# A change to a kernel

A Trainium2 kernel in Tile. Each change is traced through the code before it is run; then its result is given, and at the end why.

## The inputs

From the reference program:

~~~python
kernel_name = 'mk_conv_seq_d2_conv_nhwc512_17ea09'
~~~

The reference program's inputs, by name, type and shape:

~~~text
x: float32 [8, 32, 32, 512]
L0_conv_gn_scale: float32 [512]
L0_conv_gn_bias: float32 [512]
L0_conv_w_qkv: float32 [512, 1536]
L0_conv_b_qkv: float32 [1536]
L0_conv_w_out: float32 [512, 512]
L0_conv_b_out: float32 [512]
L1_conv_ln_g: float32 [512]
L1_conv_ln_b: float32 [512]
L1_conv_wq: float32 [512, 512]
L1_conv_bq: float32 [512]
L1_conv_wv: float32 [512, 512]
L1_conv_bv: float32 [512]
L1_conv_dw_w: float32 [512, 1, 7, 7]
L1_conv_dw_b: float32 [512]
L1_conv_pw_w: float32 [2, 512, 1, 1]
L1_conv_mq_w: float32 [512, 512]
L1_conv_mq_b: float32 [512]
L1_conv_mk_w: float32 [512, 512]
L1_conv_mk_b: float32 [512]
L1_conv_mv_w: float32 [512, 512]
L1_conv_mv_b: float32 [512]
L1_conv_mo_w: float32 [512, 512]
L1_conv_mo_b: float32 [512]
L1_conv_mlp_w: float32 [512, 512]
L1_conv_mlp_b: float32 [512]
~~~

## The kernel

This version passes the check below. Parts that the changes do not touch are left out, as marked.

~~~python
from contextlib import ExitStack
import concourse.bass as bass
import concourse.tile as tile
from concourse import mybir
from concourse.bass import ds, ts
from concourse.masks import make_identity
from concourse._compat import with_exitstack
F32 = mybir.dt.float32
I32 = mybir.dt.int32
AF = mybir.ActivationFunctionType
ALU = mybir.AluOpType
AX = mybir.AxisListType
PSUM = bass.MemoryType.PSUM
DRAM = bass.MemoryType.DRAM
P = 128
B = 8
H = W = 32
S = H * W
C = 512
NC = C // P
NT = S // P
QB = 512
NQB = S // QB
NQT = QB // P
NH = 8
HD = 64
NHP = NH // 2
GRP = 16
G = 16
NS = G * G
KS = 7
SQ = 32
NSQ = P // SQ
PADS = 2
EARLY = 6
PADW = W + 6
PADH = H + 5
class InOrder:
    class Engine:
        def __init__(self, tc, engine):
            self.tc, self.engine = tc, engine
        def __getattr__(self, name):
            op = getattr(self.engine, name)
            def issue(*args, **kwargs):
                return self.tc.keep_in_program_order(op(*args, **kwargs))
            return issue
    def __init__(self, tc):
        self.nc = tc.nc
        for name in ("tensor", "vector", "scalar", "gpsimd", "sync"):
            setattr(self, name, InOrder.Engine(tc, getattr(tc.nc, name)))
    def __getattr__(self, name):
        return getattr(self.nc, name)
class Attention:
    @staticmethod
    def by_blocks(keys):
        return keys.rearrange("p (j q s) -> p s j q", s=NSQ, q=SQ)
    def __init__(self, nc, ident, ps_mm, ps_sc, ps_av, work, dram=None):
        self.nc, self.ident, self.work, self.dram = nc, ident, work, dram
        self.ps_mm, self.ps_sc, self.ps_av = ps_mm, ps_sc, ps_av
        self.av = self.sums = None
    def scores(self, u):
        nc, n = self.nc, u["tiles"]
        nk = 2 * QB // n
        if u["at"] == 0:
            self.sums = self.work.tile([P, NQT, 2], F32, tag="sums", name="sums", bufs=3)
        u["sums"] = self.sums
        sc = [self.ps_sc.tile([P, 2 * QB], F32, tag="sc", name="sc") for _ in range(2)]
# ... lines 68 to 79 left out
        nmax = [self.work.tile([P, NQT], F32, tag="nmax", name="nmax", bufs=6) for _ in range(2)]
# ... lines 81 to 85 left out
        for h in range(2):
            e = self.work.tile([P, 2 * QB], F32, tag="e", name="e", bufs=2)
# ... lines 88 to 94 left out
    def moved(self, u, h):
        nc, shape = self.nc, [P, NSQ, NS // P, NQT, SQ]
        sq = self.work.tile(shape, F32, tag="sq", name="sq", bufs=2)
        nc.vector.transpose(
            sq.rearrange("p s j i q -> p i (s j) q"),
            u["e"][h].rearrange("p (i b q) -> p i b q", i=NQT, q=SQ),
        )
        there = self.dram.tile([P, NSQ, NS // P * QB // NSQ], F32, tag="sq_d", name="sq_d", bufs=4)
        nc.sync.dma_start(there, sq.rearrange("p s j i q -> p s (j i q)"))
        u["et", h] = self.work.tile(shape, F32, tag="et", name="et", bufs=2)
        nc.sync.dma_start(
            u["et", h].rearrange("p r j i q -> p r (j i q)"),
            there.rearrange("(r k) s x -> (k s) r x", r=NSQ),
        )
    def product(self, u):
        self.av = self.ps_av.tile([P, QB], F32, tag="av", name="av")
        av = self.av.rearrange("p (i r q) -> p r i q", i=NQT, q=SQ)
        nkt = NS // P
        for j in range(nkt):
            for h in range(2):
                self.nc.tensor.matmul(
                    av[ds(h * HD, HD)],
                    lhsT=u["v"](j, h),
                    rhs=u["et", h][:, :, j],
                    start=(j == 0),
                    stop=(j == nkt - 1),
                )
    def share(self, sums):
        nc = self.nc
        rs = self.work.tile([P, NQT, 2], F32, tag="rs2", name="rs2", bufs=2)
        nc.vector.reciprocal(rs, sums)
        self.rep = self.work.tile([P, QB], F32, tag="rep", name="rep", bufs=1)
        nc.vector.tensor_copy(
            self.rep.rearrange("p (n d) -> p n d", d=HD),
            rs.rearrange("p i h -> p (i h)").unsqueeze(2).to_broadcast([P, 2 * NQT, HD]),
        )
    def turn(self):
        nc = self.nc
        ps = self.ps_mm.tile([P, QB], F32, tag="mm", name="mm")
        for i in range(NQT):
            nc.tensor.transpose(ps[:, ts(i, P)], self.rep[:, ts(i, P)], self.ident)
        self.inv = self.work.tile([P, QB], F32, tag="inv", name="inv", bufs=1)
        nc.scalar.copy(self.inv, ps)
    def scale(self, out):
        self.nc.vector.tensor_tensor(out, self.av, self.inv, ALU.mult)
class MovedAttention(Attention):
    def push(self, before, after, **u):
# ... lines 142 to 144 left out
        if n == 0:
            self.sq = self.work.tile([P, 2, NSQ, NT, 2, SQ], F32, tag="sq", name="sq")
# ... lines 147 to 154 left out
    def moved(self):
        et = self.work.tile([P, 2, NSQ, NT, 2, SQ], F32, tag="et", name="et")
        for s in range(NSQ):
            for r in range(NSQ):
                self.nc.sync.dma_start(
                    et[ds(s, SQ, NSQ), :, r].rearrange("p h j n q -> p h (j n q)"),
                    self.sq[ts(r, SQ), :, s].rearrange("p h j n q -> p h (j n q)"),
                )
        return et
    def part(self, et, v, half, first):
        if half == 0 and first:
            self.av = self.ps_av.tile([P, QB], F32, tag="av", name="av")
# ... lines 167 to 207 left out
):
# ... lines 209 to 211 left out
    const = ctx.enter_context(tc.tile_pool(name="const", bufs=1))
    dram = ctx.enter_context(tc.tile_pool(name="dram", bufs=1, space=DRAM))
    ps_mm = ctx.enter_context(tc.tile_pool(name="ps_mm", bufs=3, space=PSUM))
    ps_sc = ctx.enter_context(tc.tile_pool(name="ps_sc", bufs=2, space=PSUM))
    ps_av = ctx.enter_context(tc.tile_pool(name="ps_av", bufs=1, space=PSUM))
    ident = const.tile([P, P], F32, tag="ident", name="ident")
    make_identity(nc, ident)
    minus_half = const.tile([P, NC], F32, tag="minus_half", name="minus_half")
    nc.gpsimd.memset(minus_half, -0.5)
    mid = [dram.tile([S, C], F32, tag=f"mid{b}", name=f"mid{b}") for b in range(B)]
    hat_d = [dram.tile([P, NT, C], F32, tag=f"hat{b}", name=f"hat_d{b}") for b in range(B)]
    def mm_tile():
        return ps_mm.tile([P, QB], F32, tag="mm", name="mm")
    def by_chunk(w):
        return w.rearrange("(c p) o -> p c o", p=P)
    def load_w(pool, w, name):
        t = pool.tile([P, NC, w.shape[1]], F32, tag=name, name=name)
        nc.sync.dma_start(t, by_chunk(w))
        return t
    def load_cols(pool, v, name):
        t = pool.tile([P, v.shape[0] // P], F32, tag=name, name=name)
        with nc.allow_non_contiguous_dma(reason="a vector onto partitions"):
            nc.sync.dma_start(t, v.rearrange("(c p) -> p c", p=P))
        return t
    def load_row(pool, v, name):
        t = pool.tile([P, C], F32, tag=name, name=name)
        nc.sync.dma_start(t, v.partition_broadcast(P))
        return t
    def add_cols(dst, w, vec, on_scalar=False):
        n = dst.shape[1]
        ps = mm_tile()
# ... lines 243 to 257 left out
    def add_row(pool, dst, w, vec):
        rep = pool.tile([P, NC, P], F32, tag="rep", name="rep_w", bufs=1)
        nc.vector.tensor_copy(rep, vec.unsqueeze(2).to_broadcast([P, NC, P]))
        ps = mm_tile()
        for c in range(NC):
            nc.tensor.matmul(
                ps, lhsT=rep[:, c, :], rhs=w[:, c, :], start=(c == 0), stop=(c == NC - 1)
            )
        nc.vector.tensor_tensor(dst, ps, dst, ALU.add)
    def rstd(dst, var, eps):
        nc.vector.tensor_scalar(dst, var, eps, None, ALU.add)
        nc.gpsimd.tensor_tensor(dst, dst, minus_half[:, 0 : dst.shape[1]], ALU.pow)
    def project(lhsT, rhs):
        ps = mm_tile()
        out = ps[:, 0 : rhs(0).shape[-1]]
        for c in range(NC):
            nc.tensor.matmul(out, lhsT=lhsT(c), rhs=rhs(c), start=(c == 0), stop=(c == NC - 1))
        return out
    due = []
    def at(place, step):
        due.append((place, len(due), step))
    def run_due(until):
        now = sorted(x for x in due if x[0] < until)
        due[:] = [x for x in due if x[0] >= until]
        for x in now:
            x[2]()
    o_d = [dram.tile([P, NC, NS], F32, tag=f"o{b}", name=f"o_d{b}") for b in range(B)]
    def conv_pad(pad, ps, bq_row, half):
        nc.vector.tensor_tensor(
            pad[:, ds(3 + half * (H // 2), H // 2), ds(3, W)],
            ps.rearrange("p (i j) -> p i j", j=W),
            bq_row.rearrange("p (i j) -> p i j", j=W),
            ALU.add,
        )
    def conv_tap(acc, pad, dww, cb, i, first, part=None):
        u, v = divmod(i, KS)
        tap = dww[:, cb, i : i + 1]
        src = pad[:, ds(u, G, 2), ds(v, G, 2)]
        acc = acc.rearrange("p (i j) -> p i j", j=G)
        if part is not None:
            to = acc if first else part.rearrange("p (i j) -> p i j", j=G)
            nc.scalar.activation(to, src, AF.Copy, scale=tap)
            if not first:
                nc.gpsimd.tensor_tensor(acc, to, acc, ALU.add)
        elif first:
            nc.vector.tensor_scalar(acc, src, tap, None, ALU.mult)
        else:
            nc.vector.scalar_tensor_tensor(acc, src, tap, acc, ALU.mult, ALU.add)
    with ExitStack() as l0:
        wp = l0.enter_context(tc.tile_pool(name="w0", bufs=1))
        work = l0.enter_context(tc.tile_pool(name="work0", bufs=2))
        nc = InOrder(tc)
        NX = 2
        NX_T = 3
        xs = {}
        def load_x(b, t):
            if b < B:
                xs[b, t] = work.tile([P, C], F32, tag="x", name="x", bufs=NX)
                nc.gpsimd.dma_start(xs[b, t], x_tok[b][ts(t, P), :])
        x2 = work.tile([P, NC, QB], F32, tag="xT", name="x2", bufs=NX_T)
        for t in range(NQT):
            xs[0, t] = work.tile([P, C], F32, tag="attT", name="x0", bufs=NQB * NHP)
# ... lines 320 to 322 left out
        wqkv = wp.tile([P, NC, 3 * C], F32, tag="wqkv", name="wqkv")
# ... lines 324 to 330 left out
        def load_weight(w):
            room_w["w"] = work.tile([P, NC, C], F32, tag="w", name="w", bufs=1)
            nc.gpsimd.dma_start(room_w["w"], by_chunk(w))
# ... lines 334 to 337 left out
        gmat = wp.tile([P, P], F32, tag="gmat", name="gmat")
# ... lines 339 to 349 left out
        att = MovedAttention(nc, ident, ps_mm, ps_sc, ps_av, work)
        xTs, qkv = {}, {}
        def norm_steps(b, start, places):
            room = {}
            def turn(t):
                blk, i = divmod(t, NQT)
                if i == 0:
                    xTs[b, blk] = work.tile([P, NC, QB], F32, tag="xT", name="xT", bufs=NX_T)
                if t == 0:
                    room["stats"] = work.tile([P, NC, NT // 2, 6], F32, tag="stats", name="stats", bufs=1)
# ... lines 360 to 367 left out
            def two_tiles(i):
                blk, half = divmod(i, NQT // 2)
                for c in range(NC):
                    nc.vector.bn_stats(
                        room["stats"][:, c, i, :], xTs[b, blk][:, c, ts(half, 2 * P)]
                    )
            def gather():
                mv = room["mv"] = work.tile([P, NC, 2], F32, tag="mv", name="mv")
                stats = room["stats"]
                for c in range(NC):
                    nc.vector.bn_aggr(mv[:, c, :], stats[:, c, :, :].rearrange("p s f -> p (s f)"))
            def means():
                mv = room["mv"]
                ps = mm_tile()
                nc.tensor.matmul(ps[:, 0:NC], lhsT=gmat, rhs=mv[:, :, 0], start=True, stop=True)
                mu = room["mu"] = work.tile([P, NC], F32, tag="mu", name="mu")
                nc.vector.tensor_copy(mu, ps[:, 0:NC])
                dev = room["dev"] = work.tile([P, NC], F32, tag="dev", name="dev")
                nc.vector.tensor_tensor(dev, mv[:, :, 0], mu, ALU.subtract)
                nc.vector.tensor_tensor(dev, dev, dev, ALU.mult)
                nc.vector.tensor_tensor(dev, dev, mv[:, :, 1], ALU.add)
            def deviations():
                ps = mm_tile()
                nc.tensor.matmul(ps[:, 0:NC], lhsT=gmat, rhs=room["dev"], start=True, stop=True)
                room["rs"] = work.tile([P, NC], F32, tag="rs", name="rs")
                rstd(room["rs"], ps[:, 0:NC], 1e-6)
                nc.vector.tensor_tensor(room["rs"], room["rs"], gsc, ALU.mult)
                room["add"] = work.tile([P, NC], F32, tag="nadd", name="nadd")
                nc.vector.tensor_tensor(room["add"], room["mu"], room["rs"], ALU.mult)
                nc.vector.tensor_tensor(room["add"], gbi, room["add"], ALU.subtract)
# ... lines 398 to 418 left out
        def qkv_steps(b, hp, places):
            room = qkv[b, hp] = {}
            def rows(name, w0, bias, blk):
                if name == "q":
                    out = room[name, blk] = work.tile([P, QB], F32, tag=name, name=name, bufs=3)
                elif blk == 0:
                    room[name] = work.tile([P, S], F32, tag=name, name=name)
                xT = xTs[b, blk]
                ps = project(lambda c: wqkv[:, c, ds(w0, P)], lambda c: xT[:, c, :])
                if name == "k":
                    out = room[name].rearrange("p (s j q) -> p s j q", s=NSQ, q=SQ)
                    out, ps = out[:, :, ts(blk, NQT), :], att.by_blocks(ps)
                scale = 1.0 if name == "k" else 1.0 / HD
                nc.scalar.activation(out, ps, AF.Identity, bias=bias, scale=scale)
            def values(t0):
                v = work.tile([P, NQT, P], F32, tag="v", name="v", bufs=3)
# ... lines 435 to 458 left out
        def out_steps(b, attT, places, last=False):
# ... lines 460 to 463 left out
            def row(name, t):
                k = (t if name == "xr" else NT + t) // NQT
                if not last or k >= NX_T:
                    return work.tile([P, C], F32, tag="xr", name=name, bufs=5)
                if k not in rows:
                    rows[k] = work.tile([P, NC, QB], F32, tag="xT", name="rows", bufs=NX_T)
                return rows[k][:, t % NQT, :]
            def fetch(t):
                room[t] = row("xr", t)
                nc.gpsimd.dma_start(room[t], src[:, t, :])
            def add(t):
                nc.gpsimd.tensor_tensor(room[t], room[t], bout, ALU.add)
            def out(t):
                room["ps", t] = project(
                    lambda c: attT[c, t // NQT][:, ts(t % NQT, P)], lambda c: room_w["w"][:, c, :]
                )
            def summed(t):
                xr = room[t]
                nc.vector.tensor_tensor(xr, room["ps", t], xr, ALU.add)
                to_mid.dma_start(dst[:, t, :], xr)
                stats = work.tile([P, 6], F32, tag="stats1", name="stats1", bufs=2)
                mv = room["mv", t] = work.tile([P, 3], F32, tag="mv1", name="mv1", bufs=3)
                nc.vector.bn_stats(stats, xr)
                nc.vector.bn_aggr(mv[:, 0:2], stats)
                rstd(mv[:, 2:3], mv[:, 1:2], 1e-5)
            def norm(t):
                xr, mv = room[t], room["mv", t]
                hat = row("hat", t)
                nc.vector.tensor_scalar(
                    hat, xr, mv[:, 0:1], mv[:, 2:3], ALU.subtract, ALU.mult
                )
                nc.gpsimd.tensor_tensor(hat, hat, lng_row, ALU.mult)
                nc.gpsimd.tensor_tensor(hat, hat, lnb_row, ALU.add)
                to_hat.dma_start(hat_d[b][:, t, :], hat)
            for t in range(NT):
                for place, what in zip(places[t], (fetch, add, out, summed, norm)):
                    at(place, lambda t=t, what=what: what(t))
        def attention_out(attT, hp, qt, n, et, sums, room):
            blk, t = divmod(qt, NQT)
            half = t // 2
            at(n + 0.02, lambda: att.part(et, room["v"], half, True))
            at(n + 1.02, lambda: att.part(et, room["v"], half, False))
            if half == 0:
                return
            def scale():
                t = attT[hp, blk] = work.tile([P, QB], F32, tag="attT", name="attT", bufs=NQB * NHP)
                att.scale(t)
            at(n + 0.9, lambda: att.share(sums))
            at(n + 1.04, att.turn)
            at(n + 1.85, scale)
        def last_places(n, t):
            place = n + (1.1 if t < NQT else 4) + 0.05 * t
            ready = n - 3.5 + 0.1 * t if t < 6 else place - 0.2
            added = ready + 1.3 if t < 6 else place - 0.07
            return ready, added, place, place + 0.001, place + 0.0775
        conv = {}
        def conv_prep():
            conv["bq"] = wp.tile([P, C], F32, tag="bq_x", name="bq_x")
            nc.gpsimd.dma_start(conv["bq"], bq.partition_broadcast(P))
            conv["dww"] = wp.tile([P, NC, KS * KS], F32, tag="dww_x", name="dww_x")
            nc.gpsimd.dma_start(conv["dww"], dw_w.rearrange("(c p) a u v -> p c (a u v)", p=P))
            conv["pad"] = wp.tile([P, PADH, PADW], F32, tag="pad_x", name="pad_x")
            nc.gpsimd.memset(conv["pad"], 0.0)
            conv["part"] = wp.tile([P, 2, NS], F32, tag="part_x", name="part_x")
        def conv_chunk(b, cb, n):
            room = {}
            def operand():
                room["hat"] = work.tile([P, NT, P], F32, tag="hat_x", name="hat_x", bufs=1)
                nc.sync.dma_start(room["hat"], hat_d[b][:, :, ts(cb, P)])
            def fill(par):
                room["ps", par] = project(
                    lambda c: room["hat"][:, par * NC + c, :], lambda c: room_w["w"][:, c, :]
                )
            def fill_end(par):
                conv_pad(conv["pad"], room["ps", par], conv["bq"], par)
            def tap(i, name, part):
                first = name not in room
                if first:
                    room[name] = work.tile([P, NS], F32, tag=name, name=name, bufs=2 if part else 1)
                conv_tap(
                    room[name], conv["pad"], conv["dww"], cb, i, first,
                    conv["part"][:, i % 2, :] if part else None,
                )
            def joined():
                nc.gpsimd.tensor_tensor(room["oa"], room["od"], room["oa"], ALU.add)
                nc.gpsimd.dma_start(o_d[b][:, cb, :], room["oa"])
            loaded, starts, counts, end = conv_plan[cb]
            at(n + loaded, operand)
            for par, place in enumerate(starts):
                at(n + place, lambda par=par: fill(par))
                at(n + int(place) + 0.85 + 0.03 * par, lambda par=par: fill_end(par))
            i = 0
            for unit, by_scalar, by_vector in counts:
                early = by_scalar if unit == end else by_scalar // 2
                for k in range(by_scalar):
                    place = 0.05 + 0.01 * k if k < early else 0.9 + 0.01 * k
                    at(n + unit + place, lambda i=i: tap(i, "oa", True))
                    i += 1
                for k in range(by_vector):
                    place = 0.86 + 0.01 * k if unit != end else 0.1 + 0.01 * k
                    at(n + unit + place, lambda i=i: tap(i, "od", False))
                    i += 1
            assert i == KS * KS
            at(n + end + 0.84, joined)
        conv_plan = [
            (20.5, (24.3, 25.3),
# ... lines 570 to 577 left out
        ]
        per = NHP * NT
        first_places = [
            (-1, -1, 1.3, -1, 0.3, 2.3),
# ... lines 582 to 603 left out
        for b in range(B):
            first = b * per
            for hp in range(1, NHP):
                places = first_places if b == 0 else pair_places
                qkv_steps(b, hp, [first + p for p in places[hp]])
            if b + 1 < B:
                norm_steps(b + 1, first, norm_places)
                qkv_steps(b + 1, 0, [first + per + p for p in pair_places[0]])
            if b > 0:
                chunks = [(b - 2, cb) for cb in range(2, NC)] + [(b - 1, cb) for cb in range(2)]
                if b == 1:
                    at(first + 15.6, lambda: load_weight(wq))
                else:
                    for place, w in ((0.95, w_out), (7.6, wq), (9.95, w_out), (15.6, wq)):
                        at(first + place, lambda w=w: load_weight(w))
                for i, cb in chunks:
                    if 0 <= i < EARLY:
                        conv_chunk(i, cb, first - per * (b - 1 - i))
                if b + 1 == B:
                    at(first + 17.9, lambda: load_weight(w_out))
            for hp in range(NHP):
                for qt in range(NT):
                    n = first + hp * NT + qt
                    if n % per == 0 and b > 0:
                        last, attT = attT, {}
                        out_steps(
                            b - 1, last,
                            [[n + p - 2.4, n + p - 1.4, n + p, int(n + p) + 0.85, n + p + 1.55]
                             for p in out_places],
                        )
                    t = qkv[b, hp]
                    et = att.push(
                        before=lambda n=n: run_due(n + 0.8),
                        after=lambda n=n: run_due(n + 1),
                        tiles=1,
                        at=qt % NQT,
                        q=t["q", qt // NQT][:, ts(qt % NQT, P)],
                        k=t["k"],
                    )
                    if et is not None:
                        attention_out(attT, hp, qt, n + 3, et, att.sums, t)
        out_steps(B - 1, attT, [last_places(B * per, t) for t in range(NT)], last=True)
        run_due(B * per + 100)
    with ExitStack() as l1:
        nc = tc.nc
        def pool(name, bufs=1):
            return l1.enter_context(tc.tile_pool(name=name, bufs=bufs, reuse_waits="tile"))
        first, raw, late, late2, cv, cvhat, wp = (
            pool(n) for n in ("first", "raw", "late", "late2", "cv", "cvhat", "w2")
        )
        work = pool("work1", 2)
        nc = InOrder(tc)
        wq_r = load_w(first, wq, "wq_r")
        wvk = wp.tile([P, NC, C], F32, tag="wvk", name="wvk")
        wvv = wp.tile([P, NC, C], F32, tag="wvv", name="wvv")
        wqq = wp.tile([P, NC, C], F32, tag="wqq", name="wqq")
        bqq, bvk, bvv, bv_c, bq_c, lng, lnb = (
            wp.tile([P, NC], F32, tag=n, name=n)
            for n in ("bqq", "bvk", "bvv", "bv_c", "bq_c", "lng", "lnb")
        )
        dwb = cv.tile([P, NC], F32, tag="dwb", name="dwb")
        dww = cv.tile([P, NC, KS * KS], F32, tag="dww", name="dww")
        pww = cv.tile([P, NC, 2], F32, tag="pww", name="pww")
        def load_small():
            with nc.allow_non_contiguous_dma(reason="small vectors onto partitions"):
                for t, v in (
                    (bvk, mk_b), (bv_c, bv), (bvv, mv_b), (bqq, mq_b), (bq_c, bq), (lng, ln_g),
                    (lnb, ln_b),
                ):
                    nc.sync.dma_start(t, v.rearrange("(c p) -> p c", p=P))
        def load_conv():
            with nc.allow_non_contiguous_dma(reason="small vectors onto partitions"):
                nc.sync.dma_start(dwb, dw_b.rearrange("(c p) -> p c", p=P))
                nc.sync.dma_start(dww, dw_w.rearrange("(c p) a u v -> p c (a u v)", p=P))
                for o in range(2):
                    nc.sync.dma_start(
                        pww[:, :, o], pw_w[o].rearrange("(c p) a b -> p (c a b)", p=P)
                    )
        refs = cv.tile([P, 2, 2], F32, tag="refs", name="refs")
        pid = cv.tile([P, 1], I32, tag="pid", name="pid")
        rc = cv.tile([P, 2], I32, tag="rc", name="rc")
        nc.gpsimd.iota(pid, pattern=[[0, 1]], base=0, channel_multiplier=1)
        nc.vector.tensor_scalar(rc[:, 0:1], pid, 4, None, ALU.logical_shift_right)
        nc.vector.tensor_scalar(rc[:, 1:2], pid, G - 1, None, ALU.bitwise_and)
        for h in range(2):
            nc.vector.tensor_copy(refs[:, h, :], rc)
        nc.vector.tensor_scalar(refs[:, 1, 0:1], refs[:, 1, 0:1], float(P // G), None, ALU.add)
        nc.vector.tensor_scalar(refs, refs, 0.5, 2.0 / G, ALU.add, ALU.mult)
        nc.vector.tensor_scalar(refs, refs, -1.0, None, ALU.add)
        pads = [cv.tile([P, PADH, PADW], F32, tag=f"pad{i}", name=f"pad{i}") for i in range(PADS)]
        for pad in pads:
            nc.gpsimd.memset(pad, 0.0)
        att = Attention(nc, ident, ps_mm, ps_sc, ps_av, work, dram)
        smps = {}
        def prep():
            wT = [work.tile([P, NC, C], F32, tag="attH", name="wT") for _ in range(2)]
            raws = {}
            def fetch(w, name):
                raws[name] = raw.tile([P, NC, C], F32, tag="hat", name="raw", bufs=2)
                nc.sync.dma_start(raws[name], by_chunk(w))
            def turn(w, k, m):
                ps = mm_tile()
                for c in range(NC):
                    nc.tensor.transpose(ps[:, ts(c, P)], w[:, c, ts(m, P)], ident)
                nc.scalar.copy(wT[k][:, m, :], ps)
            def product(dst, k, raw, i):
                ps = project(lambda m: wT[k][:, m, ts(i, P)], lambda m: raw[:, m, :])
                nc.scalar.copy(dst[:, i, :], ps)
            fetch(wv, "wv")
            fetch(mk_w, "mk")
            load_small()
            for m in range(NC):
                turn(wq_r, 0, m)
            for m in range(NC):
                turn(raws["wv"], 1, m)
            fetch(mv_w, "mv")
            for name, k, dst, bias, b_in in (
                ("mk", 1, wvk, bvk, bv_c), ("mv", 1, wvv, bvv, bv_c), ("mq", 0, wqq, bqq, bq_c)
            ):
                for i in range(NC):
                    product(dst, k, raws[name], i)
                    if name == "mq" and i == 0:
                        points(0)
                add_cols(bias, raws[name], b_in, on_scalar=True)
                if name == "mk":
                    fetch(mq_w, "mq")
                if name == "mv":
                    load_late()
        chat, room = {}, {}
        def conv_fetch(b, cb):
            chat[b, cb] = cvhat.tile([P, NT, P], F32, tag="hat", name="hat", bufs=2)
            nc.sync.dma_start(chat[b, cb], hat_d[b][:, :, ts(cb, P)])
        def conv_load(b):
            room[b, "o"] = cv.tile([P, NC, NS], F32, tag="o", name="o")
            nc.sync.dma_start(room[b, "o"], o_d[b][:, :, :])
        def fill(b, cb, par):
            hat = chat[b, cb]
            room["ps"] = project(lambda c: hat[:, par * NC + c, :], lambda c: wq_r[:, c, :])
        def fill_end(cb, par):
            conv_pad(pads[cb % PADS], room["ps"], bq_row, par)
        def tap(b, cb, i):
            if i == 0:
                room["chunk"] = cv.tile([P, NS], F32, tag="chunk", name="chunk", bufs=2)
            conv_tap(room["chunk"], pads[cb % PADS], dww, cb, i, i == 0)
            if i == KS * KS - 1:
                nc.gpsimd.dma_start(o_d[b][:, cb, :], room["chunk"])
        def conv_gelu(b):
            o = room[b, "o"]
            for cb in range(NC):
                nc.scalar.activation(o[:, cb, :], o[:, cb, :], AF.Gelu, bias=dwb[:, cb : cb + 1])
        def offsets(b):
            o = room[b, "o"]
            ps = mm_tile()
            for h in range(2):
                for cb in range(NC):
                    nc.tensor.matmul(
                        ps[:, ts(h, 2)], lhsT=o[:, cb, ts(h, P)], rhs=pww[:, cb, :],
                        start=(cb == 0), stop=(cb == NC - 1),
                    )
            room["th"] = cv.tile([P, 4], F32, tag="th", name="th")
            nc.scalar.activation(room["th"], ps[:, 0:4], AF.Tanh)
        def targets(b):
            room[b, "ii"], room[b, "wt"] = corners(room["th"])
        def gather(b, h):
            for k in range(4):
                row = room["row", k] = cv.tile([P, C], F32, tag="row", name="row", bufs=4)
                nc.gpsimd.indirect_dma_start(
                    out=row,
                    out_offset=None,
                    in_=mid[b][:, :],
                    in_offset=bass.IndirectOffsetOnAxis(ap=room[b, "ii"][:, k, h : h + 1], axis=0),
                )
        def sample(b, h):
            if h == 0:
                smps[b] = cv.tile([P, 2, C], F32, tag="smp", name="smp")
            s = smps[b][:, h, :]
            for k in range(4):
                row, weight = room["row", k], room[b, "wt"][:, k, h : h + 1]
                if k == 0:
                    nc.vector.tensor_scalar(s, row, weight, None, ALU.mult)
                else:
                    nc.vector.scalar_tensor_tensor(s, row, weight, s, ALU.mult, ALU.add)
        def points(b):
            conv_load(b)
            conv_gelu(b)
            offsets(b)
            targets(b)
            for h in range(2):
                gather(b, h)
                sample(b, h)
        def corners(th):
            vt = nc.vector
            def small(name, dt=F32):
                return cv.tile([P, 4], dt, tag=name, name=name)
            co = small("co")
            vt.tensor_tensor(co, th, refs.rearrange("p h o -> p (h o)"), ALU.add)
            vt.tensor_scalar(co, co, 1.0, G / 2.0, ALU.add, ALU.mult)
            vt.tensor_scalar(co, co, 1.0, 0.5 * (W - 1), ALU.add, ALU.mult)
            ci = small("ci", I32)
            vt.tensor_copy(ci, co)
            cf = small("cf")
            vt.tensor_copy(cf, ci)
            up = small("up")
            vt.tensor_tensor(up, cf, co, ALU.is_gt)
            c2 = cv.tile([P, 2, 4], F32, tag="c2", name="c2")
            vt.tensor_tensor(c2[:, 0, :], cf, up, ALU.subtract)
            vt.tensor_scalar(c2[:, 1, :], c2[:, 0, :], 1.0, None, ALU.add)
            w2 = cv.tile([P, 2, 4], F32, tag="w2", name="w2")
            vt.tensor_tensor(w2[:, 1, :], co, c2[:, 0, :], ALU.subtract)
            vt.tensor_scalar(w2[:, 0, :], w2[:, 1, :], -1.0, 1.0, ALU.mult, ALU.add)
            cl = cv.tile([P, 2, 4], F32, tag="cl", name="cl")
            vt.tensor_scalar(cl, c2, 0.0, float(W - 1), ALU.max, ALU.min)
            inside = cv.tile([P, 2, 4], F32, tag="inside", name="inside")
            vt.tensor_tensor(inside, cl, c2, ALU.is_equal)
            vt.tensor_tensor(w2, w2, inside, ALU.mult)
            cl4 = cl.rearrange("p a (h o) -> p a h o", o=2)
            w4 = w2.rearrange("p a (h o) -> p a h o", o=2)
            wt = cv.tile([P, 4, 2], F32, tag="wt", name="wt")
            fi = cv.tile([P, 4, 2], F32, tag="fi", name="fi")
            for k in range(4):
                ax, ay = k % 2, k // 2
                vt.tensor_tensor(wt[:, k, :], w4[:, ax, :, 1], w4[:, ay, :, 0], ALU.mult)
                vt.scalar_tensor_tensor(
                    fi[:, k, :], cl4[:, ay, :, 0], float(W), cl4[:, ax, :, 1], ALU.mult, ALU.add
                )
            ii = cv.tile([P, 4, 2], I32, tag="ii", name="ii")
            vt.tensor_copy(ii, fi)
            return ii, wt
        hat, keys, vals, queries, attH = {}, {}, {}, {}, {}
        def fetch_hat(hi):
            hat[hi] = raw.tile([P, NC, C], F32, tag="hat", name="hat_h", bufs=2)
            nc.sync.dma_start(hat[hi], hat_d[hi // 2][:, ts(hi % 2, NC), :])
        def sampled(b, c, s0, n):
            return smps[b][:, c % 2, ds(2 * s0 + c // 2, n, 2)]
        def key_step(b, hp):
            if hp == 0:
                keys[b] = late.tile([P, NHP, NS], F32, tag="keys", name="keys", bufs=2)
            ps = project(lambda c: wvk[:, c, ts(hp, P)], lambda c: sampled(b, c, 0, NS))
            nc.scalar.activation(
                keys[b][:, hp, :].rearrange("p (s j q) -> p s j q", s=NSQ, q=SQ),
                att.by_blocks(ps), AF.Identity, bias=bvk[:, hp : hp + 1],
            )
        def value_step(b, t):
            if t == 0:
                vals[b] = late2.tile([P, 2, C], F32, tag="vals", name="vals", bufs=2)
            ps = project(lambda c: sampled(b, c, t * P, P), lambda c: wvv[:, c, :])
            nc.scalar.copy(vals[b][:, t, :], ps)
        def query_step(hi, hp):
            q = queries[hi, hp] = work.tile([P, QB], F32, tag="q", name="q")
            ps = project(lambda c: wqq[:, c, ts(hp, P)], lambda c: hat[hi][:, c, :])
            nc.scalar.activation(q, ps, AF.Identity, bias=bqq[:, hp : hp + 1])
        def tmp(name, bufs):
            return work.tile([P, C], F32, tag=name, name=name, bufs=bufs)
        def back_steps(hi, start, step, tail=False):
            b, half = divmod(hi, 2)
            xs = mid[b].rearrange("(t p e) c -> e t p c", e=2, p=P)[half]
            outs = out_tok[b].rearrange("(t p e) c -> e t p c", e=2, p=P)[half]
            xr, z, zn, zT, res = {}, {}, {}, {}, {}
            def fetch(t):
                xr[t] = tmp("xr", 4)
                nc.sync.dma_start(xr[t], xs[t])
            def add(t):
                nc.gpsimd.tensor_tensor(xr[t], xr[t], bo_row, ALU.add)
            def joined(t):
                ps = project(lambda c: attH[hi][:, c, ts(t, P)], lambda c: wo[:, c, :])
                z[t] = tmp("z", 5)
                nc.vector.tensor_tensor(z[t], ps, xr[t], ALU.add)
                stats = work.tile([P, 6], F32, tag="stats", name="stats")
                mv = xr["mv", t] = work.tile([P, 3], F32, tag="mv", name="mv")
                nc.vector.bn_stats(stats, z[t])
                nc.vector.bn_aggr(mv[:, 0:2], stats)
                rstd(mv[:, 2:3], mv[:, 1:2], 1e-5)
            def norm(t):
                zn[t], mv = tmp("zn", 2), xr["mv", t]
                nc.vector.tensor_scalar(
                    zn[t], z[t], mv[:, 0:1], mv[:, 2:3], ALU.subtract, ALU.mult
                )
            def turned(t):
                ps = mm_tile()
                for c in range(NC):
                    nc.tensor.transpose(ps[:, ts(c, P)], zn[t][:, ts(c, P)], ident)
                zT[t] = tmp("zT", 2)
                nc.scalar.copy(zT[t], ps)
            def mlp(t):
                res["ps", t] = project(lambda c: zT[t][:, ts(c, P)], lambda c: wm[:, c, :])
            def biased(t):
                res[t] = tmp("res", 3)
                nc.vector.tensor_tensor(res[t], res["ps", t], bm_row, ALU.add)
            def gelu(t):
                nc.scalar.activation(res[t], res[t], AF.Gelu)
            def end(t):
                nc.gpsimd.tensor_tensor(res[t], res[t], z[t], ALU.add)
                nc.gpsimd.dma_start(outs[t], res[t])
            for t in range(NC):
                n, pair = start + step * t, start + step * (t - t % 2)
                places = (pair - 0.7, pair - 0.5), (n + 0.12, n + 0.47), (n + 0.6, n + 0.72, n + 0.95)
                if tail:
                    places = (n - 0.7, n - 0.6), (n, n + 0.01), (n + 0.11, n + 0.12, n + 0.125)
                steps = (fetch, add), (joined, norm), (turned, mlp, biased)
                for place, what in zip(sum(places, ()), sum(steps, ())):
                    at(place, lambda t=t, what=what: what(t))
                if t % 2 == 1:
                    for what, after in ((gelu, 0.96), (end, 0.97)):
                        for i in (t - 1, t):
                            at(n + (0.13 if tail else after), lambda i=i, what=what: what(i))
        def unit_steps(n):
            hi, hp = divmod(n, NHP)
            b = hi // 2
            u = dict(tiles=NQT, at=0, v=lambda j, h: vals[b][:, j, ds((2 * hp + h) * HD, HD)])
            def scores():
                u["q"], u["k"] = queries.pop((hi, hp)), keys[b][:, hp, :]
                u["e"] = att.scores(u)
            def scale():
                if hp == 0:
                    attH[hi] = work.tile([P, NHP, QB], F32, tag="attH", name="attH")
                att.scale(attH[hi][:, hp, :])
            at(n, scores)
            at(n + 0.11, lambda: att.moved(u, 0))
            at(n + 0.13, lambda: att.moved(u, 1))
            at(n + 0.54, lambda: att.share(u["sums"]))
            at(n + 0.62, att.turn)
            at(n + 1.09, lambda: att.product(u))
            at(n + 1.1, scale)
            if n + 1 < 2 * B * NHP:
                at(n + 0.17, lambda: query_step(*divmod(n + 1, NHP)))
        def conv_counts():
            taps = (B - EARLY) * NC * KS * KS
            return [0, 0] + [9] * (taps // 9) + [taps % 9]
        def conv_places():
            places = []
            for n, count in enumerate(conv_counts()):
                for j in range(count):
                    x = j / count
                    x = 0.26 + 0.2 * x / 0.45 if x < 0.45 else 0.57 + 0.36 * (x - 0.45) / 0.55
                    places.append(n + x)
            taps = KS * KS
            return [places[i : i + taps] for i in range(0, len(places), taps)]
        def conv_steps():
            chunks, filled = conv_places(), -2
            for k, places in enumerate(chunks):
                b, cb = EARLY + k // NC, k % NC
                free = max(filled, chunks[k - PADS][-1] if k >= PADS else filled)
                slots = [n + 0.49 for n in range(60) if free < n + 0.49 < places[0] - 0.05]
                slots = (slots[:2] if k < PADS else slots[-2:]) if len(slots) > 1 else [slots[0], slots[0] + 0.26]
                filled = slots[1]
                at(slots[0] - 1.8, lambda b=b, cb=cb: conv_fetch(b, cb))
                for par, place in enumerate(slots):
                    at(place, lambda b=b, cb=cb, par=par: fill(b, cb, par))
                    at(place + 0.04, lambda cb=cb, par=par: fill_end(cb, par))
                for i, place in enumerate(places):
                    at(place, lambda b=b, cb=cb, i=i: tap(b, cb, i))
        def point_steps(b):
            last = 2 * NHP * b - NHP
            at(last - 1.5, lambda: conv_load(b))
            at(last - 0.035, lambda: conv_gelu(b))
            at(last + 0.535, lambda: offsets(b))
            at(last + 0.75, lambda: targets(b))
            for h, (p0, p1) in enumerate(((0.8, 1.3), (1.31, 1.7))):
                at(last + p0, lambda h=h: gather(b, h))
                at(last + p1, lambda h=h: sample(b, h))
            first = 2 * NHP * b
            for hp, place in enumerate((-1.82, -1.81, 0.48, 2.18)):
                at(max(first + place, last + 2.18), lambda hp=hp: key_step(b, hp))
            for t, place in enumerate((-0.82, 0.11)):
                at(first + place, lambda t=t: value_step(b, t))
        def load_late():
            nonlocal bq_row, wo, wm, bo_row, bm_row
            bq_row = load_row(wp, bq, "bq_row")
            wo = load_w(late2, mo_w, "wo")
            wm = load_w(late2, mlp_w, "wm")
            bo_row = load_row(late, mo_b, "bo_row")
            bm_row = load_row(late2, mlp_b, "bm_row")
            load_conv()
        def rows():
            add_row(work, bo_row, wo, bvv)
            add_row(work, bm_row, wm, lnb)
        def scaled():
            for c in range(NC):
                nc.vector.tensor_scalar(wm[:, c, :], wm[:, c, :], lng[:, c : c + 1], None, ALU.mult)
        bq_row = wo = wm = bo_row = bm_row = None
        prep()
        fetch_hat(0)
        fetch_hat(1)
        for hp in range(NHP):
            key_step(0, hp)
        for t in range(2):
            value_step(0, t)
        query_step(0, 0)
        at(0.2, rows)
        at(0.21, scaled)
        for n in range(2 * B * NHP):
            unit_steps(n)
        conv_steps()
        for b in range(1, B):
            point_steps(b)
        for hi in range(2 * B):
            if hi > 1:
                at(NHP * (hi - 1) - 1, lambda hi=hi: fetch_hat(hi))
            if hi + 1 < 2 * B:
                back_steps(hi, NHP * (hi + 1), 1)
            else:
                back_steps(hi, NHP * (hi + 1) + 0.2, 0.1, tail=True)
        run_due(float("inf"))
_INS = [
    "x", "L0_conv_gn_scale", "L0_conv_gn_bias", "L0_conv_w_qkv", "L0_conv_b_qkv", "L0_conv_w_out",
    "L0_conv_b_out", "L1_conv_ln_g", "L1_conv_ln_b", "L1_conv_wq", "L1_conv_bq", "L1_conv_wv",
    "L1_conv_bv", "L1_conv_dw_w", "L1_conv_dw_b", "L1_conv_pw_w", "L1_conv_mq_w", "L1_conv_mq_b",
    "L1_conv_mk_w", "L1_conv_mk_b", "L1_conv_mv_w", "L1_conv_mv_b", "L1_conv_mo_w",
    "L1_conv_mo_b", "L1_conv_mlp_w", "L1_conv_mlp_b",
]
_OUTS = [((B, H, W, C), "float32")]
def kernel(**inputs):
# ... lines 1016 to 1022 left out
    for name in _INS:
        a = _np.ascontiguousarray(inputs[name])
        arrays[f"in_{name}_dram"] = a
        args.append(nc.dram_tensor(f"in_{name}_dram", a.shape, _mybir.dt.from_np(a.dtype), kind="ExternalInput").ap())
    for i, (shape, dtype) in enumerate(_OUTS):
        dt = _mybir.dt.from_np(_np.dtype(dtype))
        args.append(nc.dram_tensor(f"out_{i}_dram", shape, dt, kind="ExternalOutput").ap())
    with _tile.TileContext(nc) as tc:
        attention_then_deformable_attention(tc, *args)
    r = _run(nc, [arrays], core_ids=[0])
    return r.results[0]["out_0_dram"]
~~~

## The check

Each version is built for the chip and then run in the instruction-level simulator with its race detector on. The run must end, and the outputs must be finite and agree with the reference within bounds. A version can fail by a data race, a semaphore race, a deadlock, NaN or inf, wrong values, a read of memory that it has not written, or a refusal by the build. The simulator fills memory that was never written with NaN and refuses most reads of bytes that still belong to an earlier tile. Tile gives a tile its slot at its first write; tiles of one tag take their slots in the order in which the code first writes them, while other ready work may be reordered; a deadlock over slots is found when the kernel is built. The race detector takes semaphore waits and drains, with what follows from them, as order. Queue order serves between TensorE's matmuls and transposes, except in the row-tile case below; on another engine it does not order a compute instruction's write after an earlier compute instruction's read, whatever the distance. It also counts as data races, when nothing orders them, two engines on one PSUM bank and 32-partition quadrant, reads included; two matmuls from different row tiles of one tiling mode into one bank and quadrant; and two Pool instructions in which different Q7 cores both read or both write the same 16 partitions, the cores being counted from each operand's start partition. A wait on an engine's compute instruction covers its earlier compute instructions. Most reads of SBUF or PSUM bytes last written under another tensor's name are refused, padding included.

## Change 1, to the kernel above

~~~diff
--- before.py
+++ after.py
@@ -693,6 +693,7 @@
         pads = [cv.tile([P, PADH, PADW], F32, tag=f"pad{i}", name=f"pad{i}") for i in range(PADS)]
         for pad in pads:
             nc.gpsimd.memset(pad, 0.0)
+        parts = cv.tile([P, 2, NS], F32, tag="parts", name="parts")
         att = Attention(nc, ident, ps_mm, ps_sc, ps_av, work, dram)
         smps = {}
         def prep():
@@ -739,14 +740,16 @@
         def fill(b, cb, par):
             hat = chat[b, cb]
             room["ps"] = project(lambda c: hat[:, par * NC + c, :], lambda c: wq_r[:, c, :])
-        def fill_end(cb, par):
-            conv_pad(pads[cb % PADS], room["ps"], bq_row, par)
-        def tap(b, cb, i):
+        def fill_end(lane, par):
+            conv_pad(pads[lane], room["ps"], bq_row, par)
+        def tap(b, cb, i, lane):
             if i == 0:
-                room["chunk"] = cv.tile([P, NS], F32, tag="chunk", name="chunk", bufs=2)
-            conv_tap(room["chunk"], pads[cb % PADS], dww, cb, i, i == 0)
+                room["chunk", lane] = cv.tile([P, NS], F32, tag="chunk", name="chunk", bufs=PADS)
+            chunk = room["chunk", lane]
+            part = parts[:, i % 2, :] if lane else None
+            conv_tap(chunk, pads[lane], dww, cb, i, i == 0, part)
             if i == KS * KS - 1:
-                nc.gpsimd.dma_start(o_d[b][:, cb, :], room["chunk"])
+                nc.gpsimd.dma_start(o_d[b][:, cb, :], chunk)
         def conv_gelu(b):
             o = room[b, "o"]
             for cb in range(NC):
@@ -754,14 +757,16 @@
         def offsets(b):
             o = room[b, "o"]
             ps = mm_tile()
+            for cb in range(NC):
+                nc.tensor.matmul(
+                    ps[0:2, 0:NS], lhsT=pww[:, cb, :], rhs=o[:, cb, :],
+                    start=(cb == 0), stop=(cb == NC - 1),
+                )
+            th = cv.tile([2, NS], F32, tag="th", name="th")
+            nc.scalar.activation(th, ps[0:2, 0:NS], AF.Tanh)
+            room["th"] = mm_tile()[:, 0:4]
             for h in range(2):
-                for cb in range(NC):
-                    nc.tensor.matmul(
-                        ps[:, ts(h, 2)], lhsT=o[:, cb, ts(h, P)], rhs=pww[:, cb, :],
-                        start=(cb == 0), stop=(cb == NC - 1),
-                    )
-            room["th"] = cv.tile([P, 4], F32, tag="th", name="th")
-            nc.scalar.activation(room["th"], ps[:, 0:4], AF.Tanh)
+                nc.tensor.transpose(room["th"][:, ts(h, 2)], th[:, ts(h, P)], ident[0:2, 0:2])
         def targets(b):
             room[b, "ii"], room[b, "wt"] = corners(room["th"])
         def gather(b, h):
@@ -892,20 +897,21 @@
             def gelu(t):
                 nc.scalar.activation(res[t], res[t], AF.Gelu)
             def end(t):
-                nc.gpsimd.tensor_tensor(res[t], res[t], z[t], ALU.add)
-                nc.gpsimd.dma_start(outs[t], res[t])
+                (nc.vector if tail else nc.gpsimd).tensor_tensor(res[t], res[t], z[t], ALU.add)
+                (nc.sync if tail else nc.gpsimd).dma_start(outs[t], res[t])
             for t in range(NC):
                 n, pair = start + step * t, start + step * (t - t % 2)
-                places = (pair - 0.7, pair - 0.5), (n + 0.12, n + 0.47), (n + 0.6, n + 0.72, n + 0.95)
+                places = (pair - 0.7, pair - 0.5), (n + 0.05, n + 0.13), (n + 0.6, n + 0.72, n + 0.95)
                 if tail:
-                    places = (n - 0.7, n - 0.6), (n, n + 0.01), (n + 0.11, n + 0.12, n + 0.125)
+                    turn = n + 0.15 + 0.005 * (t > 0)
+                    places = (n - 0.7, n - 0.6), (n, n + 0.01), (turn, n + 0.25, n + 0.26)
                 steps = (fetch, add), (joined, norm), (turned, mlp, biased)
                 for place, what in zip(sum(places, ()), sum(steps, ())):
                     at(place, lambda t=t, what=what: what(t))
-                if t % 2 == 1:
-                    for what, after in ((gelu, 0.96), (end, 0.97)):
-                        for i in (t - 1, t):
-                            at(n + (0.13 if tail else after), lambda i=i, what=what: what(i))
+                ends = [t - 1, t] if t % 2 and not tail else [t] if tail else []
+                for what, after in ((gelu, 0.96), (end, 0.97)):
+                    for i in ends:
+                        at(n + (after - 0.69 if tail else after), lambda i=i, what=what: what(i))
         def unit_steps(n):
             hi, hp = divmod(n, NHP)
             b = hi // 2
@@ -918,53 +924,50 @@
                     attH[hi] = work.tile([P, NHP, QB], F32, tag="attH", name="attH")
                 att.scale(attH[hi][:, hp, :])
             at(n, scores)
-            at(n + 0.11, lambda: att.moved(u, 0))
-            at(n + 0.13, lambda: att.moved(u, 1))
-            at(n + 0.54, lambda: att.share(u["sums"]))
+            at(n + 0.12, lambda: att.moved(u, 0))
+            at(n + 0.14, lambda: att.moved(u, 1))
+            at(n + 0.2, lambda: att.share(u["sums"]))
             at(n + 0.62, att.turn)
-            at(n + 1.09, lambda: att.product(u))
-            at(n + 1.1, scale)
+            at(n + 1.15, lambda: att.product(u))
+            at(n + 1.155, scale)
             if n + 1 < 2 * B * NHP:
                 at(n + 0.17, lambda: query_step(*divmod(n + 1, NHP)))
-        def conv_counts():
-            taps = (B - EARLY) * NC * KS * KS
-            return [0, 0] + [9] * (taps // 9) + [taps % 9]
-        def conv_places():
-            places = []
-            for n, count in enumerate(conv_counts()):
-                for j in range(count):
-                    x = j / count
-                    x = 0.26 + 0.2 * x / 0.45 if x < 0.45 else 0.57 + 0.36 * (x - 0.45) / 0.55
-                    places.append(n + x)
-            taps = KS * KS
-            return [places[i : i + taps] for i in range(0, len(places), taps)]
         def conv_steps():
-            chunks, filled = conv_places(), -2
-            for k, places in enumerate(chunks):
-                b, cb = EARLY + k // NC, k % NC
-                free = max(filled, chunks[k - PADS][-1] if k >= PADS else filled)
-                slots = [n + 0.49 for n in range(60) if free < n + 0.49 < places[0] - 0.05]
-                slots = (slots[:2] if k < PADS else slots[-2:]) if len(slots) > 1 else [slots[0], slots[0] + 0.26]
-                filled = slots[1]
-                at(slots[0] - 1.8, lambda b=b, cb=cb: conv_fetch(b, cb))
-                for par, place in enumerate(slots):
-                    at(place, lambda b=b, cb=cb, par=par: fill(b, cb, par))
-                    at(place + 0.04, lambda cb=cb, par=par: fill_end(cb, par))
-                for i, place in enumerate(places):
-                    at(place, lambda b=b, cb=cb, i=i: tap(b, cb, i))
+            for lane, chunks in enumerate(((0, 3, 6), (1, 2, 4, 5, 7))):
+                unit, left, free = 3, 0, 0.3
+                for k in chunks:
+                    b, cb = EARLY + k // NC, k % NC
+                    fills = [n + 0.49 for n in range(60) if n + 0.49 > free][:2]
+                    at(fills[0] - 1.8, lambda b=b, cb=cb: conv_fetch(b, cb))
+                    for par, place in enumerate(fills):
+                        at(place, lambda b=b, cb=cb, par=par: fill(b, cb, par))
+                        at(place + 0.04, lambda lane=lane, par=par: fill_end(lane, par))
+                    unit = int(fills[1]) + 1
+                    i = 0
+                    while i < KS * KS:
+                        points = unit % (2 * NHP) in range(NHP, NHP + 3)
+                        count = 6 if lane else 2 if points else 4
+                        for j in range(count):
+                            if i == KS * KS:
+                                break
+                            place = 0.156 + 0.002 * j if lane else 0.25 + 0.01 * j
+                            at(unit + place, lambda b=b, cb=cb, i=i, lane=lane: tap(b, cb, i, lane))
+                            free = unit + place
+                            i += 1
+                        unit += 1
         def point_steps(b):
             last = 2 * NHP * b - NHP
             at(last - 1.5, lambda: conv_load(b))
             at(last - 0.035, lambda: conv_gelu(b))
             at(last + 0.535, lambda: offsets(b))
             at(last + 0.75, lambda: targets(b))
-            for h, (p0, p1) in enumerate(((0.8, 1.3), (1.31, 1.7))):
+            for h, (p0, p1) in enumerate(((0.8, 1.22), (1.23, 2.22))):
                 at(last + p0, lambda h=h: gather(b, h))
                 at(last + p1, lambda h=h: sample(b, h))
             first = 2 * NHP * b
-            for hp, place in enumerate((-1.82, -1.81, 0.48, 2.18)):
-                at(max(first + place, last + 2.18), lambda hp=hp: key_step(b, hp))
-            for t, place in enumerate((-0.82, 0.11)):
+            for hp, place in enumerate((-0.82, -0.815, 0.185, 1.18)):
+                at(first + place, lambda hp=hp: key_step(b, hp))
+            for t, place in enumerate((-0.81, 0.18)):
                 at(first + place, lambda t=t: value_step(b, t))
         def load_late():
             nonlocal bq_row, wo, wm, bo_row, bm_row
@@ -1000,9 +1003,9 @@
             if hi > 1:
                 at(NHP * (hi - 1) - 1, lambda hi=hi: fetch_hat(hi))
             if hi + 1 < 2 * B:
-                back_steps(hi, NHP * (hi + 1), 1)
+                back_steps(hi, NHP * (hi + 1) + 1, 1)
             else:
-                back_steps(hi, NHP * (hi + 1) + 0.2, 0.1, tail=True)
+                back_steps(hi, NHP * (hi + 1) + 1, 0.1, tail=True)
         run_due(float("inf"))
 _INS = [
     "x", "L0_conv_gn_scale", "L0_conv_gn_bias", "L0_conv_w_qkv", "L0_conv_b_qkv", "L0_conv_w_out",
~~~

### Trace

1. Hunks in order.
- New SBUF tile `parts` [128,2,256] fp32, 2 KiB per partition, pool `cv`.
- `fill_end` and `tap` take a `lane`; lane 1 uses ScalarE and GpSimd through `parts`; tag `chunk` has `bufs=PADS` = 2.
- `offsets`: swapped matmul into `ps[0:2, 0:NS]`, `th` becomes [2,256], two transposes into a second `mm` tile, `room["th"]` now in PSUM.
- `back_steps`: tail engines and places change.
- `unit_steps`: places of `moved`, `share`, `product`, `scale`.
- `conv_steps` rewritten for two lanes; touches `cvhat` tag `hat`, `room["ps"]`, `pads`, `o_d`.
- `point_steps`: places of gather, sample, keys, values.
- `back_steps` start one unit later.

2. Emission order. `run_due(float("inf"))` sorts by (place, registration), and `InOrder` passes every instruction through `keep_in_program_order`. Places therefore fix the program order from which dependencies are drawn.

3. Lane 1 (chunks 1, 2, 4, 5, 7; six taps a unit, 49 taps take nine units, the last with one tap).
- k=1: fills 0.49, 1.49; taps in units 2 to 10; `free` 10.156.
- k=2: fills 10.49, 11.49; taps 12 to 20.
- k=4 (b=7, cb=0): fills 20.49, 21.49; taps 22 to 30.
- k=5: fills 30.49, 31.49; taps 32 to 40.
- k=7 (b=7, cb=3): fills 40.49, 41.49; taps 42 to 50; last at 50.156.

4. Lane 0 (chunks 0, 3, 6; two taps when unit % 8 is 4, 5 or 6, else four).
- k=0: fills 0.49, 1.49. Running totals from unit 2: 4, 8, 10, 12, 14, 18, 22, 26, 30, 34, 36, 38, 40, 44, 48 at unit 16; last tap at 17.25.
- k=3 (b=6, cb=3): fills 17.49, 18.49. From unit 19: 4, 6, 8, 10, 14, 18, 22, 26, 30, 32, 34, 36, 40, 44, 48 at unit 33; last tap at 34.25.
- k=6 (b=7, cb=2): fills 34.49, 35.49. From unit 36: 2, 4, 6, 10, 14, 18, 22, 26, 28, 30, 32, 36, 40, 44, 48 at unit 50; last tap at 51.25.

5. Is `o_d[b]` complete before `conv_load(b)` reads it? The read is `at(last - 1.5, lambda: conv_load(b))` with `last = 8b - 4`. For b=6 the place is 42.5, after the latest store at 34.25. For b=7 the place is 52 - 1.5 = 50.5. Chunks 4, 5 and 7 are stored at 30.156, 40.156 and 50.156. Chunk 6 is stored by `nc.gpsimd.dma_start(o_d[b][:, cb, :], chunk)` only at i = 48. Recount by units 36 to 50: units 36, 37, 38, 44, 45, 46 give 6 × 2 = 12; units 39 to 43 and 47 to 50 give 9 × 4 = 36; the sum is 48, taps i = 0 to 47. Tap 48 falls at 51.25, after 50.5. The first layer writes `o_d` only under `0 <= i < EARLY`, so b ≤ 5. So `nc.sync.dma_start(room[b, "o"], o_d[b][:, :, :])` is emitted before any write of `o_d[7][:, 2, :]`, and the later store is a write after that read. The load reads 128 × 256 unwritten fp32 values on every schedule, if the build gets that far.

6. Do the two lanes collide in `room["ps"]`? Chunks 0 and 1 both fill at 0.49 and 1.49, and both `fill_end` calls stand at 0.53 and 1.53. Lane 0 registers first, so the order is `fill(6,0,0)`, `fill(6,1,0)`, `fill_end(0,0)`, `fill_end(1,0)`. Both ends read `room["ps"]`, which holds chunk 1's projection. `pads[0]` gets chunk 1's data, chunk 0's `mm` tile is never read, and `o_d[6][:, 0, :]` is finite but wrong. Later fills (10, 11, 17, 18, 20, 21, 30, 31, 34, 35, 40, 41) never coincide. This fault shows only at the final comparison.

7. Slots of `chunk` (2) and `cvhat` `hat` (2). Each lane holds one `chunk` at a time: lane 1's next first tap (12.156) follows its store (10.156). Under strict rotation chunk 2 would take chunk 1's slot (first writes 2.156, 2.25, 12.156, 19.25, 22.156); chunk 4 at 22.156 finds chunk 2's slot free since 20.156 while chunk 3 is live until 34.25. With any free slot taken, two suffice. Fetches fall at -1.31 (twice), 8.69, 15.69, 18.69, 28.69, 32.69, 38.69, each tile last read 2.8 later; at most two are live.

8. `raw` tag `hat` and `attH` (2 slots). `attH[hi]` is first written at 4hi + 1.155; `joined` reads it at 4hi + 5.05 + t, up to 4hi + 8.05; the last `scale` into it is at 4hi + 4.155. `attH[hi+2]` starts at 4hi + 9.155, after the last read. In the tail `attH[15]` is complete at 64.155 and read from 65. `fetch_hat` is unchanged.

9. `sums`, `rep`, `av`. `share` at n + 0.2, `turn` at n + 0.62, `scale` of unit n at n + 1.155, before the next `turn` at n + 1.62, so `self.inv` is the right one. `et` (2 slots): unit n + 1's `moved` at n + 1.12 now writes its second DMA into a new `et` tile before unit n's `product` at n + 1.15 reads both old ones. The passing order was `product` 1.09, then `moved` 1.11. Can this cycle? The SP queue waits for the slot until the product's matmuls end; these need only unit n's `et` loads, earlier on SP, `vals`, and the `av` slot freed by the earlier `scale`. TensorE work between n + 1.12 and n + 1.15: `joined` is at .05, so none. `scores` is partly left out. The printed lines give a stall, not a cycle.

10. `mm` slots (3) around `offsets`. At last + 0.535 two tiles are taken; the first is freed by Tanh, `room["th"]` lives until `targets` at last + 0.75. `turned` (.6) and `att.turn` (.62) are drained by ScalarE copies; `mlp` (.72) lives until `biased` (.95). Two long-lived tiles at most. In the tail, `mlp` at n + 0.25 ends at n + 0.26. Operands: the transposes take fp32 [2,128] with `ident[0:2, 0:2]` into [128,2]; nothing accumulates there. `corners` has one PSUM input on VectorE, which the Trainium skill, "PSUM — Partial Sum Buffer", allows. Column order (h, o) matches `refs`.

11. Samples and keys. `first = last + 4`; `sample(b,1)` at last + 2.22 precedes `key_step` at last + 3.18. Keys for hp = 1, 2, 3 are written before units first + 1, + 2, + 3. `gather(b,1)` at 1.23 follows `sample(b,0)` at 1.22, keeping `row` within four slots. `value_step` t=1 at first + 0.18 precedes the first `product` at first + 1.15. `parts` halves are written by ScalarE before GpSimd reads them. `z` (5 slots): `z[t]` lives from n + 0.05 to at most n + 1.97. Space grows by about 3 KiB (`parts`, `th`); the total cannot be formed.

12. Ranking. A build refusal for space or a slot cycle at `et` would come first, but no printed line shows one. Step 5 is certain and strikes during the run: a load of never-written DRAM in `o_d[7]`. Should the read be let through, NaN enters Gelu and Tanh. Step 6's wrong values come only at the end. The forecast is failure by a read of unwritten memory.

Verdict before the run: it reads memory that it has not written, or goes out of bounds (chance of passing: 2 in 100).

### Result

The version was refused by the build.

~~~text
ValueError: Not enough space for pool "work1" with 80.46875 kb per partition, max_allocated=0 in MemoryType.SB. There was 79.8125 kb per partition left
  Pool allocated at kernel.py:650
  line 1034, in kernel: attention_then_deformable_attention(tc, *args)
~~~

## Trying a fix

The build refuses pool "work1": it asks 80.46875 KiB per partition where 79.8125 are left, 0.65625 KiB short. The change adds no tag to "work1"; it enlarges "cv", opened earlier. `parts` takes 2 KiB, and `th = cv.tile([2, NS], ...)` takes 1 KiB although it fills two partitions, against 16 bytes of data before. A repair must free at least 672 bytes. `th` is dead after the transposes, before `gather` writes any `row`, so it can borrow a 2 KiB `row` slot; both halves of `parts` stay. Steps 5 and 6 name further faults hidden by this refusal: chunk (7, 2) is stored after its load, and both lanes share `room["ps"]`. Step 9's order also leaves `moved` asking for `et` slots before `product` releases them. All three are mended too.

~~~diff
--- before.py
+++ after.py
@@ -738,9 +738,9 @@
             room[b, "o"] = cv.tile([P, NC, NS], F32, tag="o", name="o")
             nc.sync.dma_start(room[b, "o"], o_d[b][:, :, :])
-        def fill(b, cb, par):
+        def fill(b, cb, par, lane):
             hat = chat[b, cb]
-            room["ps"] = project(lambda c: hat[:, par * NC + c, :], lambda c: wq_r[:, c, :])
+            room["ps", lane] = project(lambda c: hat[:, par * NC + c, :], lambda c: wq_r[:, c, :])
         def fill_end(lane, par):
-            conv_pad(pads[lane], room["ps"], bq_row, par)
+            conv_pad(pads[lane], room["ps", lane], bq_row, par)
         def tap(b, cb, i, lane):
             if i == 0:
@@ -763,5 +763,5 @@
                     start=(cb == 0), stop=(cb == NC - 1),
                 )
-            th = cv.tile([2, NS], F32, tag="th", name="th")
+            th = cv.tile([2, NS], F32, tag="row", name="th", bufs=4)
             nc.scalar.activation(th, ps[0:2, 0:NS], AF.Tanh)
             room["th"] = mm_tile()[:, 0:4]
@@ -929,6 +929,6 @@
             at(n + 0.2, lambda: att.share(u["sums"]))
             at(n + 0.62, att.turn)
-            at(n + 1.15, lambda: att.product(u))
-            at(n + 1.155, scale)
+            at(n + 1.11, lambda: att.product(u))
+            at(n + 1.115, scale)
             if n + 1 < 2 * B * NHP:
                 at(n + 0.17, lambda: query_step(*divmod(n + 1, NHP)))
@@ -941,5 +941,5 @@
                     at(fills[0] - 1.8, lambda b=b, cb=cb: conv_fetch(b, cb))
                     for par, place in enumerate(fills):
-                        at(place, lambda b=b, cb=cb, par=par: fill(b, cb, par))
+                        at(place, lambda b=b, cb=cb, par=par, lane=lane: fill(b, cb, par, lane))
                         at(place + 0.04, lambda lane=lane, par=par: fill_end(lane, par))
                     unit = int(fills[1]) + 1
@@ -947,5 +947,5 @@
                     while i < KS * KS:
                         points = unit % (2 * NHP) in range(NHP, NHP + 3)
-                        count = 6 if lane else 2 if points else 4
+                        count = 6 if lane else 3 if points else 4
                         for j in range(count):
                             if i == KS * KS:
~~~

Returning 1 KiB leaves 80.8125 KiB for 80.46875. With three taps in the point units, lane 0 ends at 15.27, 30.26 and 45.25, and lane 1 at 50.156, all before the load at 50.5. At 30.49 the lanes now fill together, two `mm` tiles of three, kept apart by the lane key. `product` at 1.11 precedes `moved` at 1.12. What remains is the unseen scheduling inside `scores` and the new two-row transposes, so a pass is likelier than not. Chance of passing: 80 in 100.

The patched version passed the check.

The pass confirms that the borrowed `row` slot frees enough space, leaves both halves of `parts` in place and cures the fault for the check; the patched version was not run on a chip. `th` gives up its own slot and now also waits for an older `row` tile; `smp`, unused until `sample`, is another possible place. "All three are mended too" counts step 9's order as a fault, which no run shows. No run tested the other hunks alone.

## Why change 1 failed

A pool must fit in the SBUF that earlier pools leave; the rule comes from the message. Each slot is rounded up to 32 bytes, so the change adds 3,040 bytes to `cv`: 2,048 for `parts`, and 992 for `th`, from 32 to 1,024. Before it, 2,368 spare bytes protected `work1`. The faults of steps 5 and 6 were not run: the build stopped first.

On a chip. The build refuses this version, so no program exists and nothing reaches a chip.

The trace in hindsight. Step 11 measured the growth correctly, then stopped: "Space grows by about 3 KiB (`parts`, `th`); the total cannot be formed." It can be formed closely enough: the shapes and `bufs` of the second layer's tiles are printed, and the widths of `wq_r`, `wo` and `wm` follow from their use.

The pools before `work1` add up in bytes: `const` 544, `first` 8,192, `raw` 16,384, `late` 10,240, `late2` 26,624, `cv` 34,080, `cvhat` 8,192, `w2` 26,848, total 131,104. The printed tiles of `work1` add up to 82,400, the size in the message, and with them the sum is 213,504. The Trainium skill, "SBUF — State Buffer", gives about 208 KiB usable per partition, 212,992 bytes, so the sum is over by 512. The printed tiles do not account for the remaining 160 bytes of the shortfall.

Step 12's "no printed line shows one" is therefore false for space. The counts that decide steps 5 and 6 hold on recount, and the patched version mends both. Step 1's "`back_steps` start one unit later" does not hold for the tail, whose start moves from + 0.2 to + 1.

To carry over. When a change adds or widens SBUF tiles, add up every open pool's tags (slot bytes times `bufs`) against the roughly 208 KiB usable per partition before ranking run-time faults. A tile of two partitions such as `[2, NS]` still counts at its full row length.
